# A change to a kernel

A Trainium2 kernel in raw Bass. Each change is traced through the code before it is run; then its result is given, and at the end why.

## The inputs

From the reference program:

~~~python
kernel_name = 'mk_adaln_ffn_d2_seqx_r8_b6c822'
~~~

The reference program's inputs, by name, type and shape:

~~~text
x: float32 [8, 256, 128]
cond_64: float32 [8, 64]
mask_BxS_bf1: bool [8, 256]
L0_cond_g_norm: float32 [128]
L0_cond_Wq: float32 [128, 1024]
L0_cond_Wkv: float32 [128, 128]
L0_cond_q_scale: float32 [64]
L0_cond_k_scale: float32 [64]
L0_cond_null_attn_bias: float32 [16]
L0_cond_w0: float32 [1, 128]
L0_cond_b0: float32 [128]
L0_cond_g0: float32 [128]
L0_cond_w1: float32 [128, 128]
L0_cond_b1: float32 [128]
L0_cond_g1: float32 [128]
L0_cond_w2: float32 [128, 16]
L0_cond_b2: float32 [16]
L0_cond_Wout: float32 [1024, 128]
L0_cond_g_out: float32 [128]
L0_ffn_Wr: float32 [128, 8]
L0_ffn_rb: float32 [8]
L0_ffn_W1: float32 [8, 128, 256]
L0_ffn_W2: float32 [8, 256, 128]
L0_ffn_W3: float32 [8, 128, 256]
L0_ffn_Ws1: float32 [128, 256]
L0_ffn_Ws2: float32 [256, 128]
L0_ffn_Ws3: float32 [128, 256]
L1_cond_wt: float32 [8, 128]
L1_cond_wg: float32 [8, 64]
L1_cond_w_gate: float32 [8, 128, 64]
L1_cond_w_up: float32 [8, 128, 64]
L1_cond_w_down: float32 [8, 64, 128]
L1_cond_sw_gate: float32 [128, 128]
L1_cond_sw_up: float32 [128, 128]
L1_cond_sw_down: float32 [128, 128]
L1_ffn_attn_mask: bool [512, 512]
L1_ffn_Wg: float32 [128, 16]
L1_ffn_Wq: float32 [16, 128, 64]
L1_ffn_bq: float32 [16, 64]
L1_ffn_Wkv: float32 [16, 128, 128]
L1_ffn_bkv: float32 [16, 128]
L1_ffn_Wo: float32 [16, 64, 128]
L1_ffn_bo: float32 [128]
L1_ffn_ln_g: float32 [128]
L1_ffn_ln_b: float32 [128]
~~~

## The kernel

This version passes the check below. Parts that the changes do not touch are left out, as marked.

~~~python
from contextlib import ExitStack
import concourse.bass as bass
from concourse import mybir
F32 = mybir.dt.float32
F32R = mybir.dt.float32r
I32 = mybir.dt.int32
BF16 = mybir.dt.bfloat16
U8 = mybir.dt.uint8
ALU = mybir.AluOpType
ACT = mybir.ActivationFunctionType
AX = mybir.AxisListType.X
P = 128
B, S, D = 8, 256, 128
T = S // P
HEADS, DH = 16, 64
PAIRS = HEADS // 2
GROUPS = HEADS // 4
HALF = HEADS // 2
E = 8
HID = 256
HC = HID // P
# ... lines 22 to 41 left out
NROWS = sum(n for _, n in ROWS)
# ... lines 43 to 47 left out
KT = S + 2
SB1, SB0 = 0, KT
SW = KT + P + 2
# ... lines 51 to 57 left out
LEAD = 3
# ... lines 59 to 62 left out
QROUNDS = 5
# ... lines 64 to 66 left out
def offsets(parts):
    at, out = 0, {}
# ... lines 69 to 72 left out
def parts(b):
    return {"att": 0 <= b < B, "pre": b < B - 1, "moe": 1 <= b <= B, "tail": b >= 2}
# ... lines 75 to 81 left out
        return sum(len(m_order(parts(i))) for i in range(-1, b))
    return b * len(M_ALL) + sum(len(m_order(parts(i))) for i in (-1, 0)) - len(M_ALL)
def m_use(name, b, has):
    return m_first(b) + m_order(has).index(name)
def d_use(name, m):
    return m * ND + D_ALL.index(name)
def each_reversed(ap):
    return bass.AP(ap.tensor, ap.offset + P - 1, [list(ap.ap[0]), [P, ap.free_size() // P], [-1, P]])
def wait(eng, sem, value):
    if isinstance(value, int) and value <= 0:
        return
    eng.wait_ge(sem, value)
class Steps:
    def __init__(self, eng, sem, per):
        self.eng, self.sem, self.per = eng, sem, per
    def start(self, b):
        self.b, self.k = b, 0
    def link(self, ins):
        self.k += 1
        ins.then_inc(self.sem, 1)
        self.eng.wait_ge(self.sem, self.b * self.per + self.k)
    def end(self):
        assert self.k == self.per, (self.k, self.per)
def build(nc, x_in, mask_in, split_in, down_in, rows_in, krows_in, cols_in, mats_in, sel_dram, rel_dram, out):
    with ExitStack() as ctx:
        def sb(name, shape, dt=F32):
            return ctx.enter_context(nc.sbuf_tensor(name, shape, dt))
        def sem(name):
            return ctx.enter_context(nc.semaphore(name))
        def bank(name):
            return ctx.enter_context(nc.psum_tensor(name, [P, 512], F32))
        bank_s = [bank("bank_s0"), bank("bank_s1")]
        bank_pt = bank("bank_pt")
        bank_pv = bank("bank_pv")
        bank_m = bank("bank_m")
# ... lines 117 to 122 left out
        bias_b = sb("bias_b", [P, HEADS, SW])
        mask_u8 = sb("mask_u8", [P, B, S], U8)
        mask_row, idle = sb("mask_row", [P, SW]), sb("idle", [P, HEADS + 2])
# ... lines 126 to 128 left out
        kscale = sb("kscale", [P, 1])
        cond_logit = sb("cond_logit", [P, B * E])
        null_out = sb("null_out", [P, D])
        xn = sb("xn", [P, T, D])
        xnT_hi, xnT_lo = sb("xnT_hi", [P, S], F32R), sb("xnT_lo", [P, S], F32R)
        q_raw = sb("q_raw", [P, T, HEADS * DH])
# ... lines 135 to 149 stand in the diff
        y_stat, y_mv = sb("y_stat", [P, T, 6]), sb("y_mv", [P, T, 2])
        y_var, y_rstd = sb("y_var", [P, T]), sb("y_rstd", [P, T])
        yT_hi, yT_lo = sb("yT_hi", [P, S], F32R), sb("yT_lo", [P, S], F32R)
        act_g = sb("act_g", [P, 512])
# ... lines 154 to 161 left out
        o_stat, o_mv = sb("o_stat", [P, T, 6]), sb("o_mv", [P, T, 2])
        o_var, o_rstd = sb("o_var", [P, T]), sb("o_rstd", [P, T])
        norm, resid = sb("norm", [P, T, D]), sb("resid", [P, T, D])
        rows = oT[:].rearrange("p a s -> p (a s)")[:, 0:NROWS]
# ... lines 166 to 172 stand in the diff
        hT = acc[:].rearrange("p t d -> p (t d)")
        rel = prob[0:HEADS, 3, 0:REL]
        nv_rep, nk_sq, nk_scale = yn[:, 0, :], acc[:, 0, :], acc[:, 1, 0:1]
        so, do, ro, ko, mo = offsets(SPLIT), offsets(DOWN), offsets(ROWS), offsets(KROWS), offsets(MATS)
        def piece(c):
            return HEAD + c * PIECE, min(HEAD + (c + 1) * PIECE, NSPLIT)
        def hi(name, a=0, n=None):
            at, size = so[name]
            return w_hi[:, at + a:at + a + (size if n is None else n)]
        def lo(name, a=0, n=None):
            at, size = so[name]
            return w_lo[:, at + a:at + a + (size if n is None else n)]
        def dn(name, i):
            return down[:, do[name][0] + i * D:do[name][0] + (i + 1) * D]
        def row(name):
            return rows[:, ro[name][0]:ro[name][0] + ro[name][1]]
# ... lines 189 to 194 left out
        ident = mat("ident")
        sel_in = probT[0:E].rearrange("p a s -> p (a s)")[:, 0:E // 2 * P]
        def mask_bias(engine, h):
            engine.tensor_tensor(bias_b[:, h, SB1:SB1 + S + 1], bias_all[:, h, :], mask_row[:, SB1:SB1 + S + 1], ALU.add)
            return engine.tensor_tensor(bias_b[:, h, SB0:SB0 + P + 1], bias_all[:, h, P:S + 1],
                                        mask_row[:, SB0:SB0 + P + 1], ALU.add)
        ld_small, ld_mats, ld_krows, ld_x0, ld_x = (sem(n) for n in ("ld_small", "ld_mats", "ld_krows", "ld_x0", "ld_x"))
        ld_mask, ld_down, ld_head = sem("ld_mask"), sem("ld_down"), sem("ld_head")
        ld_sel, ld_null = sem("ld_sel"), sem("ld_null")
        ld_piece = [sem(f"ld_piece{c}") for c in range(PIECES)]
        rel_stored, out_stored = sem("rel_stored"), sem("out_stored")
        bias_loaded = [sem(f"bias_loaded{g}") for g in range(GROUPS)]
        hi_split, lo_split = sem("hi_split"), sem("lo_split")
        head_hi, head_lo, sel_ready = sem("head_hi"), sem("head_lo"), sem("sel_ready")
        net_pe, net_act, net_dve, rel_ready = sem("net_pe"), sem("net_act"), sem("net_dve"), sem("rel_ready")
        set_pe, set_dve = sem("set_pe"), sem("set_dve")
        steps_norm, steps_route, steps_last = (sem(n) for n in ("steps_norm", "steps_route", "steps_last"))
        set_var, set_root = sem("set_var"), sem("set_root")
        steps_pre = sem("steps_pre")
        y_guarded, y_rooted, o_guarded, o_rooted = (sem(n) for n in ("y_guarded", "y_rooted", "o_guarded", "o_rooted"))
        sum_ready = sem("sum_ready")
# ... lines 216 to 223 stand in the diff
        r_stored, r_loaded, o_scaled = sem("r_stored"), sem("r_loaded"), sem("o_scaled")
        yn_ready = sem("yn_ready")
        g_full, act_ready, g_read = sem("g_full"), sem("act_ready"), sem("g_read")
        u_full, u_read = sem("u_full"), sem("u_read")
        w_hi_ready = sem("w_hi_ready")
        diff_ready, tanh_ready, w_ready = sem("diff_ready"), sem("tanh_ready"), sem("w_ready")
        resid_ready, norm_ready = sem("resid_ready"), sem("norm_ready")
        gain_ready, out_ready = sem("gain_ready"), sem("out_ready")
# ... lines 232 to 236 left out
        KT_ZEROED, NK_COLUMNS, NV_COPIED, COND_COPIED0, COND_COPIED1, LOGIT, SET = range(1, 8)
        @block.sync
        def _(sp):
            def spread_sums(i, b):
                n = 2 * b + i
                sp.wait_ge(m_free, m_use(f"RT{i}", b, parts(b)) + 1)
                wait(sp, r_loaded, 32 * n)
                if n == 0:
                    for g in range(GROUPS):
                        sp.wait_ge(bias_loaded[g], 16)
# ... lines 247 to 254 stand in the diff
                                 src).then_inc(r_loaded, 16)
            sp.dma_start(cols[:], cols_in).then_inc(ld_small, 16)
            net = ro["nk"][0]
            sp.dma_start(rows[:, 0:net], rows_in[0:net].partition_broadcast(P)).then_inc(ld_small, 16)
            x_v = x_in.rearrange("b (t p) d -> p (b t) d", p=P)
            sp.dma_start(x_sb[:, 0:T, :], x_v[:, 0:T, :]).then_inc(ld_x0, 16)
            sp.dma_start(mats[:], mats_in).then_inc(ld_mats, 16)
            sp.dma_start(stage_head, split_in[:, 0:HEAD]).then_inc(ld_head, 16)
            sp.dma_start(rows[:, net:NROWS], rows_in[net:NROWS].partition_broadcast(P)).then_inc(ld_null, 16)
            sp.dma_start(sel_in, sel_dram).then_inc(ld_sel, 16)
            sp.dma_start(mask_u8[:], mask_in.partition_broadcast(P)).then_inc(ld_mask, 16)
            sp.dma_start(krows[:], krows_in.partition_broadcast(P)).then_inc(ld_krows, 16)
            sp.dma_start(x_sb[:, T:B * T, :], x_v[:, T:B * T, :]).then_inc(ld_x, 16)
            sp.wait_ge(rel_ready, 1)
            sp.dma_start(rel_dram, rel).then_inc(rel_stored, 16)
            sp.wait_ge(rel_stored, 16)
            for g in range(GROUPS):
                band = bass.AP(rel_dram.tensor, 4 * g * REL, [[1, P], [REL, 4], [1, S]])
                sp.dma_start(bias_all[:, 4 * g:4 * g + 4, 0:S], band).then_inc(bias_loaded[g], 16)
            sp.dma_start(down[:], down_in).then_inc(ld_down, 16)
            for c in range(PIECES):
                if c >= 2:
                    sp.wait_ge(lo_split, c - 1)
                a, b = piece(c)
                sp.dma_start(stage[c % 2][:, 0:b - a], split_in[:, a:b]).then_inc(ld_piece[c], 16)
# ... lines 280 to 282 left out
            def store(m):
                sp.wait_ge(out_ready, m + 1)
                sp.dma_start(out_v[m], norm[:]).then_inc(out_stored, 16)
# ... lines 286 to 291 left out
            sp.wait_ge(out_stored, 16 * B)
        @block.tensor
        def _(pe):
            def split3(dst, a_hi, a_lo, b_hi, b_lo):
                nc.tensor.matmul(dst, a_hi, b_hi, start=True, stop=False)
                nc.tensor.matmul(dst, a_lo, b_hi, start=False, stop=False)
                return nc.tensor.matmul(dst, a_hi, b_lo, start=False, stop=True)
            def take_m(name, b, has):
                wait(pe, m_free, m_use(name, b, has))
# ... lines 301 to 321 stand in the diff
                wait(pe, pt_copied, n)
                p = prob[:, h % 4, :]
                nc.tensor.transpose(bank_pt[:, 0:P], p[:, SB0:SB0 + P], ident)
                nc.tensor.transpose(bank_pt[:, P:2 * P], p[:, SB1:SB1 + P], ident)
                nc.tensor.transpose(bank_pt[:, 2 * P:3 * P], p[:, SB1 + P:SB1 + 2 * P], ident).then_inc(pt_full, 1)
            def values(g, b):
                n = b * PAIRS + g
                pe.wait_ge(pt_copied, 2 * n + 2)
                if g == 0:
                    pe.wait_ge(val_ready, b + 1)
                wait(pe, o_copied, n)
                first, second = (probT[:, (2 * g + j) % 4, :] for j in range(2))
                low, high = bank_pv[0:DH, 0:S], bank_pv[DH:P, 0:S]
                nc.tensor.matmul(low, val[:, 0, :], first[:, 0:S], start=True, stop=False)
                nc.tensor.matmul(high, val[:, 0, :], second[:, 0:S], start=True, stop=False)
                nc.tensor.matmul(low[:, P:S], val[:, 1, :], first[:, S:S + P], start=False, stop=True)
                nc.tensor.matmul(high[:, P:S], val[:, 1, :], second[:, S:S + P], start=False,
                                 stop=True).then_inc(pv_done, 1)
            def sums_transpose(i, b, has):
                take_m(f"RT{i}", b, has)
                pe.wait_ge(sum_ready, 2 * b + i + 1)
                nc.tensor.transpose(bank_m[0:T * HALF, 0:P], r_sum[:, i],
                                    ident).then_inc(m_full, 1)
            def out_projection(b, has):
                take_m("WO", b, has)
                pe.wait_ge(o_scaled, 2 * b)
                for t in range(T):
                    for j in range(PAIRS):
                        mm = nc.tensor.matmul(bank_m[:, t * D:(t + 1) * D], oT[:, j, t * P:(t + 1) * P], dn("wout", j),
                                              start=(j == 0), stop=(j == PAIRS - 1))
                mm.then_inc(m_full, 1)
            def x_transposes(b, has):
                take_m("XT", b, has)
                pe.wait_ge(xn_ready, b + 2)
                for t in range(T):
                    mm = nc.tensor.transpose(bank_m[:, t * P:(t + 1) * P], xn[:, t, :], ident)
                mm.then_inc(m_full, 1)
            def q_round(r, b, has):
                take_m(f"Q{r}", b, has)
                t, c = r // 2, r % 2 * 512
                split3(bank_m[:], xnT_hi[:, t * P:(t + 1) * P], xnT_lo[:, t * P:(t + 1) * P],
                       hi("wq", c, 512), lo("wq", c, 512)).then_inc(m_full, 1)
            def kv_round(b, has):
                take_m("KV", b, has)
                for t in range(T):
                    mm = split3(bank_m[:, t * P:(t + 1) * P], xnT_hi[:, t * P:(t + 1) * P],
                                xnT_lo[:, t * P:(t + 1) * P], hi("wkv"), lo("wkv"))
                mm.then_inc(m_full, 1)
            def k_transposes(b, has):
                take_m("KT", b, has)
                pe.wait_ge(kn_ready, b + 2)
                for t in range(T):
                    mm = nc.tensor.transpose(bank_m[:, t * P:(t + 1) * P], kn[:, t, :], ident)
                mm.then_inc(m_full, 1)
            def take_d(name, m):
                wait(pe, d_free, d_use(name, m))
            def tok_transposes(name, src, ready, m):
# ... lines 379 to 381 left out
                for t in range(T):
                    mm = nc.tensor.transpose(bank_d[:, t * P:(t + 1) * P], src[:, t, :], ident)
                mm.then_inc(d_full, 1)
            def logits(name, weight, m):
                take_d(name, m)
                for t in range(T):
                    mm = split3(bank_d[:, t * E:(t + 1) * E], yT_hi[:, t * P:(t + 1) * P],
                                yT_lo[:, t * P:(t + 1) * P], hi(weight), lo(weight))
                mm.then_inc(d_full, 1)
            def gate_up(k, m):
                if k < X0:
                    parts = [(("w3", "w1"), (k * HC + c) * P) for c in range(HC)]
                else:
                    pairs = {X0: [X1 - 1], X0 + 1: [0, 1], X0 + 2: [2, 3]}[k]
                    parts = [(("mg", "mu"), j * P) for j in pairs]
                for side, (dst, read, full) in enumerate(((bank_g, g_read, g_full), (bank_u, u_read, u_full))):
                    wait(pe, read, m * NGU + k)
                    for c, (names, at) in enumerate(parts):
                        mm = split3(dst[:, c * S:(c + 1) * S], hi(names[side], at, P), lo(names[side], at, P),
                                    yT_hi[:], yT_lo[:])
                    mm.then_inc(full, 1)
            def expert_down(e, m):
                take_d(f"D{e}", m)
                pe.wait_ge(u_read, m * NGU + e + 1)
                for t in range(T):
                    for c in range(HC):
                        h0 = (e % 2) * 512 + c * S + t * P
                        mm = nc.tensor.matmul(bank_d[:, t * D:(t + 1) * D], hid[:, h0:h0 + P], dn("w2", e * HC + c),
                                              start=(c == 0), stop=(c == HC - 1))
                mm.then_inc(d_full, 1)
            def weight_transposes(m):
                take_d("WT", m)
                pe.wait_ge(w_ready, 2 * m + 2)
                for t in range(T):
                    mm = nc.tensor.transpose(bank_d[0:E, t * P:(t + 1) * P], w_tok[:, t, :], ident)
                mm.then_inc(d_full, 1)
            def weight_rows(r, m):
                take_d(f"WB{r}", m)
                for j in range(2):
                    dst, pair = bank_d[:, j * S:(j + 1) * S], sel[:, (2 * r + j) * P:(2 * r + j + 1) * P]
                    nc.tensor.matmul(dst, pair, wT_hi[:], start=True, stop=False)
                    mm = nc.tensor.matmul(dst, pair, wT_lo[:], start=False, stop=True)
                mm.then_inc(d_full, 1)
            def layer1_down(m):
                take_d("DOWN", m)
                for t in range(T):
                    for j in range(X1):
                        mm = nc.tensor.matmul(bank_d[:, t * D:(t + 1) * D], hid[:, j * S + t * P:j * S + (t + 1) * P],
                                              dn("wd", j), start=(j == 0), stop=(j == X1 - 1))
                mm.then_inc(d_full, 1)
            def turn(b, has):
                att, pre, moe, tail = (has[n] for n in ("att", "pre", "moe", "tail"))
                m, m1 = b - 1, b - 2
                for h in range(HEADS):
# ... lines 436 to 446 stand in the diff
                        k_transposes(b, has)
                    if isinstance(b, int) and b == 1 and h == 6:
                        pe.wait_ge(lo_split, PIECES)
# ... lines 450 to 456 left out
                    if pre and h == 1:
# ... lines 458 to 461 left out
                    if moe and h == 0:
                        values(PAIRS - 1, m)
# ... lines 464 to 493 left out
            def hidden_transposes(layer):
                pe.wait_ge(net_dve, (HS0, HS1)[layer])
                for t in range(2):
                    mm = nc.tensor.transpose(bank_pt[:, t * P:(t + 1) * P], hs[:, t, :], ident)
                mm.then_inc(net_pe, 1)
            first = parts(-1)
# ... lines 500 to 503 left out
            for t in range(2):
                mm = nc.tensor.matmul(bank_pv[:, t * D:(t + 1) * D], hT[:, t * P:(t + 1) * P], mat("w1m"),
                                      start=True, stop=True)
            mm.then_inc(net_pe, 1)
            pe.wait_ge(head_lo, 1)
            for r in range(4):
                q_round(r, -1, first)
            hidden_transposes(1)
            kv_round(-1, first)
# ... lines 513 to 515 left out
            nc.tensor.transpose(bank_s[1][:, 0:P], row("nk"), ident).then_inc(set_pe, 1)
            nc.tensor.transpose(bank_d[:, 0:P], row("nv"), ident).then_inc(set_pe, 1)
            for half, dst in enumerate((bank_u, bank_g)):
                for i in range(4):
                    b0 = (4 * half + i) * DH
                    mm = nc.tensor.transpose(dst[0:DH, i * P:(i + 1) * P], row("cond")[:, b0:b0 + DH], ident)
# ... lines 522 to 531 stand in the diff
                                      start=True, stop=True)
            mm.then_inc(set_pe, 1)
            pe.wait_ge(ld_down, 16)
            for j in range(PAIRS):
                mm = nc.tensor.matmul(bank_u[:, 0:D], nv_rep, dn("wout", j), start=(j == 0), stop=(j == PAIRS - 1))
            mm.then_inc(set_pe, 1)
            for b in range(B + 2):
                if b == 1:
                    pe.wait_ge(set_dve, SET)
                    pe.wait_ge(sel_ready, 1)
                turn(b, parts(b))
        @block.scalar
        def _(act):
            def split_hi(c):
                act.wait_ge(ld_piece[c], 16)
                a, b = piece(c)
                nc.scalar.activation(w_hi[:, a:b], stage[c % 2][:, 0:b - a], ACT.Copy).then_inc(hi_split, 1)
            def net_tanh(layer):
                act.wait_ge(net_dve, (TANH0_IN, TANH1_IN)[layer])
                nc.scalar.activation(hs, hb, ACT.Tanh, scale=0.5).then_inc(net_act, 1)
# ... lines 552 to 558 stand in the diff
                    i = nc.scalar.activation(dst, src, ACT.Copy, scale=scale)
# ... lines 560 to 571 stand in the diff
                    act.wait_ge(m_full, m_use("WO", b, has) + 1)
                nc.scalar.activation(oT[:, g, :].rearrange("p (t s) -> p t s", t=T), each_reversed(bank_pv[:, 0:S]),
                                     ACT.Copy).then_inc(o_copied, 1)
            def copy_sums(i, b, has):
                act.wait_ge(m_full, m_use(f"RT{i}", b, has) + 1)
                wait(act, r_stored, 16 * (2 * b + i - 1))
                nc.scalar.activation(rT[:, i, :], each_reversed(bank_m[0:T * HALF, 0:P]).rearrange("p a s -> p (a s)"),
                                     ACT.Copy).then_inc(m_free, 1)
            def copy_x(b, has):
                copy_m("XT", b, has, xnT_hi[:], col("g_norm")).then_inc(m_hi, 1)
            def copy_q_round(r, b, has):
                if r == 0:
                    wait(act, qn_ready, (b + 1) * GROUPS)
                copy_m(f"Q{r}", b, has, q_raw[:, r // 2, r % 2 * 512:(r % 2 + 1) * 512]).then_inc(m_free, 1)
            def copy_kv(b, has):
                wait(act, val_ready, b + 1)
# ... lines 588 to 596 stand in the diff
                p = prob[:, h % 4, :]
                for t, (at, w) in enumerate(((SB0, P + 1), (SB1, S + 1))):
                    i = nc.scalar.activation(p[:, at:at + w], p[:, at:at + w], ACT.Exp, scale=-1.0,
                                             bias=s_min[:, h % 4, t:t + 1], accum_out=s_sum[:, t, h:h + 1])
                i.then_inc(p_ready, 1)
            def copy_pt(h, b):
                n = b * HEADS + h
                act.wait_ge(pt_full, n + 1)
                wait(act, pv_done, n // 2 - 1)
                nc.scalar.activation(probT[:, h % 4, :], bank_pt[:, 0:3 * P], ACT.Copy).then_inc(pt_copied, 1)
            def gate_act(k, m):
                n = m * NGU + k
                act.wait_ge(g_full, n + 1)
                wait(act, g_read, n)
                w = S if k == X0 else 512
                if k < X0:
                    i = nc.scalar.activation(act_g[:, 0:w], bank_g[:, 0:w], ACT.Tanh, scale=0.5)
# ... lines 614 to 616 left out
            def copy_hi(name, scale, m):
                act.wait_ge(d_full, d_use(name, m) + 1)
                nc.scalar.activation(yT_hi[:], bank_d[:, 0:S], ACT.Copy, scale=scale).then_inc(d_hi, 1)
            def route_tanh(i, m):
                act.wait_ge(diff_ready, 2 * m + i + 1)
                nc.scalar.activation(ldiff[:], ldiff[:], ACT.Tanh, scale=1.0 if i == 0 else 0.5).then_inc(tanh_ready, 1)
            def turn(b, has):
                att, pre, moe, tail = (has[n] for n in ("att", "pre", "moe", "tail"))
                m, m1 = b - 1, b - 2
                for h in range(HEADS):
# ... lines 627 to 634 left out
                    if pre and h == 12:
# ... lines 636 to 640 left out
                    if tail:
# ... lines 642 to 645 left out
                        if h == 3:
                            act.wait_ge(d_full, d_use("WT", m1) + 1)
                            nc.scalar.activation(wT_hi[:], bank_d[0:E, 0:S], ACT.Copy).then_inc(w_hi_ready, 1)
                        if h in (1, 2, 3):
                            gate_act(X0 + h - 1, m1)
                    if moe and 6 < h < 6 + X0:
# ... lines 652 to 659 stand in the diff
                        copy_q(FIRST_PAIRS_AT[h], b + 1, b, has)
                    if tail and h == 5:
                        act.wait_ge(d_full, d_use("DOWN", m1) + 1)
                        wait(act, out_stored, 16 * m1)
                        nc.scalar.activation(norm[:].rearrange("p t d -> p (t d)"), bank_d[:, 0:T * D],
                                             ACT.Copy).then_inc(d_free, 1)
                    if pre and h in Q_AT:
                        copy_q_round(Q_AT[h], b, has)
                    if pre and h == 6:
# ... lines 669 to 671 left out
                    if att and h >= 5 and h % 2 == 1:
                        copy_o(h // 2 - 1, b, has)
                    if att and h in (6, 14):
                        copy_sums(h // 8, b, has)
                    ahead = h + LEAD
                    if att and ahead < HEADS:
                        exps(ahead, b)
                    if pre and ahead >= HEADS:
                        exps(ahead - HEADS, b + 1)
                    if piece_at(b, h) is not None:
                        split_hi(piece_at(b, h))
            first = parts(-1)
# ... lines 684 to 686 left out
            nc.scalar.activation(w_hi[:, 0:HEAD], stage_head, ACT.Copy).then_inc(head_hi, 1)
            nc.scalar.activation(sel[:], sel_in, ACT.Copy).then_inc(sel_ready, 1)
            copy_x(-1, first)
            copy_q_round(0, -1, first)
            net_tanh(1)
            for r in range(1, 4):
# ... lines 693 to 708 stand in the diff
        def _(pool):
            def inverse_root(y, x):
                return nc.gpsimd.tensor_tensor(y, x, minus_half[:, 0:x.shape[1]], ALU.pow)
            def split_lo(c):
                pool.wait_ge(hi_split, c + 1)
                a, b = piece(c)
                nc.gpsimd.tensor_tensor(w_lo[:, a:b], stage[c % 2][:, 0:b - a], w_hi[:, a:b].bitcast(F32),
                                        ALU.subtract).then_inc(lo_split, 1)
            def batch_mask(h, b, done=1):
                wait(pool, s_read, b * HEADS + h + 1)
                if h == 0:
                    pool.wait_ge(mask_ready, b + 2)
                mask_bias(nc.gpsimd, h).then_inc(batch_bias, done)
            def square(k, b, has):
# ... lines 723 to 730 stand in the diff
                else:
                    src = kv_raw[:, :, 0:DH]
                    dst = sq[:, k % 2, 0:T * DH].rearrange("p (t d) -> p t d", t=T)
                nc.gpsimd.tensor_tensor(dst, src, src, ALU.mult).then_inc(sq_ready, 1)
# ... lines 735 to 750 stand in the diff
                o = oT[:, i * PAIRS // 2:(i + 1) * PAIRS // 2, :]
                nc.gpsimd.tensor_tensor(o, o, r_rep[:], ALU.mult).then_inc(o_scaled, 1)
            def turn(b, has):
                for h in range(HEADS):
                    if has["moe"] and h == 0:
                        scale_o(1, b - 1)
                    if has["att"] and h == 11:
# ... lines 758 to 765 stand in the diff
                            square(Q_AT[h - 1], b, has)
                        if h == 7:
                            square(4, b, has)
# ... lines 769 to 774 left out
                    if has["tail"] and h == 1:
                        pool.wait_ge(d_free, d_use("X1T", b - 2))
                        wait(pool, out_ready, b - 2)
                        nc.gpsimd.tensor_tensor(resid[:], acc[:], krow("ln_b")[:, None, :].broadcast_to([P, T, D]),
                                                ALU.add).then_inc(resid_ready, 1)
                    if has["tail"] and h == 15:
                        pool.wait_ge(norm_ready, b - 1)
                        nc.gpsimd.tensor_tensor(norm[:], norm[:], krow("ln_g")[:, None, :].broadcast_to([P, T, D]),
# ... lines 783 to 786 left out
                    if piece_at(b, h) is not None:
                        split_lo(piece_at(b, h))
            first = parts(-1)
# ... lines 790 to 796 left out
            nc.gpsimd.tensor_tensor(w_lo[:, 0:HEAD], stage_head, w_hi[:, 0:HEAD].bitcast(F32),
                                    ALU.subtract).then_inc(head_lo, 1)
            for k in range(QROUNDS):
                square(k, -1, first)
                if k == 0:
# ... lines 802 to 808 stand in the diff
            for h in range(HEADS // 2):
                if h % 4 == 0:
                    pool.wait_ge(bias_loaded[h // 4], 16)
                if h == HEADS // 2 - 1:
                    pool.wait_ge(half_bias, 2)
# ... lines 814 to 821 stand in the diff
        def _(dve):
            V = nc.vector
            chain = Steps(dve, sem("steps_set"), 0)
            chain.start(0)
# ... lines 826 to 829 left out
            def rsqrt_begin(steps, y, x, tmp):
                steps.link(V.tensor_scalar(y.bitcast(I32), x.bitcast(I32), -0.5, RSQRT_MAGIC, ALU.mult, ALU.add))
                steps.link(V.tensor_tensor(tmp, y, y, ALU.mult))
                steps.link(V.scalar_tensor_tensor(out=tmp, in0=tmp, scalar=-0.5, in1=x, op0=ALU.mult, op1=ALU.mult))
                steps.link(V.scalar_tensor_tensor(out=y, in0=tmp, scalar=1.5, in1=y, op0=ALU.add, op1=ALU.mult))
            def rsqrt_end(steps, y, x, tmp):
                steps.link(V.tensor_tensor(tmp, y, y, ALU.mult))
                steps.link(V.scalar_tensor_tensor(out=tmp, in0=tmp, scalar=HALLEY_A, in1=x, op0=ALU.mult, op1=ALU.mult))
                steps.link(V.scalar_tensor_tensor(out=tmp, in0=tmp, scalar=HALLEY_B, in1=tmp, op0=ALU.add, op1=ALU.mult))
                steps.link(V.scalar_tensor_tensor(out=y, in0=tmp, scalar=1.875, in1=y, op0=ALU.add, op1=ALU.mult))
            def carry_wait(at):
                V.memset(idle[:, at:at + 1], 0.0)
            def score_min(h, b):
                n = b * HEADS + h
                dve.wait_ge(s_full, n + 1)
                dve.wait_ge(batch_bias, n + 1)
                wait(dve, pt_full, n - 3)
# ... lines 847 to 851 left out
                i.then_inc(s_read, 1)
# ... lines 853 to 857 left out
            def take_output(b, has):
                use = m_use("WO", b, has)
                dve.wait_ge(m_full, use + 1)
                V.tensor_tensor(yn[:], bank_m[:, 0:T * D].rearrange("p (t d) -> p t d", t=T),
                                null_out[:, None, :].broadcast_to([P, T, D]), ALU.add).then_inc(m_free, 1)
            def output_stats(b, has):
                norm_steps.start(b - 1)
                dve.wait_ge(m_free, m_use("WO", b, has) + 1)
# ... lines 866 to 880 left out
            def take_mask(b):
                wait(dve, batch_bias, (b + 1) * HEADS)
# ... lines 883 to 891 left out
            def x_low(b):
                dve.wait_ge(m_hi, b + 2)
                V.scalar_tensor_tensor(out=xnT_lo[:], in0=bank_m[:, 0:S], scalar=col("g_norm"),
                                       in1=xnT_hi[:].bitcast(F32), op0=ALU.mult, op1=ALU.subtract).then_inc(m_free, 1)
            def sum_squares(k, b):
                dve.wait_ge(sq_ready, (b + 1) * QROUNDS + k + 1)
                if k < 4:
                    dst, n = ss[:, k * E:(k + 1) * E], 512
                else:
                    dst, n = ss[:, T * HEADS:T * HEADS + T], T * DH
                V.tensor_reduce(dst, sq[:, k % 2, 0:n].rearrange("p (h d) -> p h d", d=DH), AX,
                                ALU.add).then_inc(ss_ready, 1)
            def inverse_norms(b):
                dve.wait_ge(ss_ready, (b + 2) * QROUNDS)
                pre_steps.start(b + 1)
                pre_steps.link(V.tensor_scalar(ss[:], ss[:], 1e-24, None, ALU.max))
                rsqrt_begin(pre_steps, rn[:], ss[:], rn_tmp[:])
            def normalise_k(b):
                rsqrt_end(pre_steps, rn[:], ss[:], rn_tmp[:])
                pre_steps.end()
                for t in range(T):
                    i = V.tensor_scalar(kn[:, t, :].rearrange("p (c d) -> p c d", c=2),
# ... lines 914 to 927 stand in the diff
                                ALU.subtract).then_inc(val_ready, 1)
            def token_low(name, i, scale, m):
                dve.wait_ge(d_hi, 2 * m + i + 1)
                V.scalar_tensor_tensor(out=yT_lo[:], in0=bank_d[:, 0:S], scalar=scale, in1=yT_hi[:].bitcast(F32),
                                       op0=ALU.mult, op1=ALU.subtract).then_inc(d_free, 1)
            def route_begin(i, m):
                route_steps.start(2 * m + i)
                each = [P, T, E]
                use = d_use(f"LOG{i}", m)
                dve.wait_ge(d_full, use + 1)
                src = bank_d[:, 0:T * E].rearrange("p (t e) -> p t e", t=T)
                if i == 0:
                    V.tensor_scalar(lg[:], src, SCALE_R0, None, ALU.mult).then_inc(d_free, 1)
                    dve.wait_ge(d_free, use + 1)
                    route_steps.link(V.tensor_tensor(cand[:, :, 0:E], lg[:], krow("rb")[:, None, :].broadcast_to(each),
                                                     ALU.add))
                else:
                    V.tensor_tensor(lg[:], src, cond_logit[:, bass.ds(m * E, E)][:, None, :].broadcast_to(each),
                                    ALU.add).then_inc(d_free, 1)
                    dve.wait_ge(d_free, use + 1)
                    route_steps.link(V.tensor_scalar(cand[:, :, 0:E], lg[:], 1.0, None, ALU.mult))
                carry_wait(HEADS)
                for t in range(T):
                    first = V.max(out=top8[:, t, :], in_=cand[:, t, 0:E])
# ... lines 952 to 972 left out
            def gate_up(k, m):
# ... lines 974 to 978 left out
                at = k % 2 * 512 if k < X0 else {X0: 4 * S, X0 + 1: 0, X0 + 2: 512}[k]
# ... lines 980 to 990 left out
            def add_expert(e, m):
                use = d_use(f"D{e}", m)
                dve.wait_ge(d_full, use + 1)
                wait(dve, d_free, use)
                if e == 0:
                    dve.wait_ge(w_ready, 2 * m + 1)
                    wait(dve, resid_ready, m)
                for t in range(T):
                    before = x_sb[:, m * T + t, :] if e == 0 else acc[:, t, :]
                    scale = w_tok[:, t, e:e + 1] if e < E else 0.5
# ... lines 1001 to 1003 left out
            def weights_low(m):
                dve.wait_ge(w_hi_ready, m + 1)
                V.tensor_tensor(wT_lo[:], bank_d[0:E, 0:S], wT_hi[:].bitcast(F32), ALU.subtract).then_inc(d_free, 1)
# ... lines 1007 to 1023 left out
            def last_scale(m):
                dve.wait_ge(o_rooted, m + 1)
                for t in range(T):
                    i = V.tensor_scalar(norm[:, t, :], norm[:, t, :], o_mv[:, t, 0:1], o_rstd[:, t:t + 1],
                                        ALU.subtract, ALU.mult)
                i.then_inc(norm_ready, 1)
            def turn(b, has):
                att, pre, moe, tail = (has[n] for n in ("att", "pre", "moe", "tail"))
                m, m1 = b - 1, b - 2
                for h in range(HEADS):
                    if pre and h == 0:
                        normalise_x(b)
                    if pre and h == 1:
                        x_low(b)
                    if att and h in (5, 13):
                        invert_sums(h // 8, b)
                    if moe and h == 3:
# ... lines 1041 to 1048 stand in the diff
                        if h == 3:
                            weights_low(m1)
                        if h in (1, 2, 3):
                            gate_up(X0 + h - 1, m1)
                    if moe and 6 < h < 6 + X0:
                        gate_up(h - 6, m)
                    ahead = h + LEAD
                    if att and ahead < HEADS:
                        score_min(ahead, b)
                    if pre and ahead >= HEADS:
                        score_min(ahead - HEADS, b + 1)
                    if att and h == 0:
# ... lines 1061 to 1097 left out
            def bias_layer(layer, early, *meanwhile):
# ... lines 1099 to 1121 left out
                V.tensor_tensor(hb, hb, row(f"g{layer}")[:, None, :].broadcast_to(both), ALU.mult).then_inc(net_dve, 1)
# ... lines 1123 to 1130 left out
            def x_stats(a, b, begin=True, end=True):
                if begin:
                    for i in range(a, b):
                        stat = V.bn_stats(x_stat[:, i, :], x_sb[:, i, :])
                    chain.link(stat)
                    for i in range(a, b):
                        stat = V.bn_aggr(x_mv[:, i, :], x_stat[:, i, :])
                    chain.link(stat)
# ... lines 1139 to 1146 left out
                normalise_x(-1)
            def null_key():
                V.tensor_tensor(kscale[:], col("q_scale"), col("k_scale"), ALU.mult)
                dve.wait_ge(ld_null, 16)
# ... lines 1151 to 1158 stand in the diff
                       lambda: sum_squares(2, -1))
            dve.wait_ge(net_pe, HW2)
            V.memset(rel[:, S:REL], BIG)
            V.tensor_scalar(rel[:, 0:S], bank_pv[0:HEADS, 0:S], col("b2", HEADS), -1.0, ALU.add,
                            ALU.mult).then_inc(rel_ready, 1)
            V.memset(mask_row[:, S:S + 2], 0.0)
            V.memset(mask_row[:, SB0 + P:SW], 0.0)
# ... lines 1166 to 1170 left out
            for k in range(3, QROUNDS):
                sum_squares(k, -1)
            inverse_norms(-1)
            normalise_k(-1)
# ... lines 1175 to 1186 stand in the diff
                dve.wait_ge(set_pe, COND_T0 + half)
                V.tensor_copy(cond_rep[:, 4 * half:4 * half + 4, :],
                              src[0:DH, :].rearrange("p (b n) -> p b n", b=4)).then_inc(set_dve, 1)
            dve.wait_ge(mask_ready, 1)
# ... lines 1191 to 1199 left out
            V.tensor_copy(cond_logit[:], bank_d[:, 0:B * E]).then_inc(set_dve, 1)
            x_stats(T, B * T, begin=False)
            dve.wait_ge(set_pe, NULL_OUT)
            V.tensor_copy(null_out[:], bank_u[:, 0:D]).then_inc(set_dve, 1)
            for b in range(B + 2):
                turn(b, parts(b))
def kernel(**inputs):
# ... lines 1207 to 1225 left out
    rows = c([i["L0_cond_w0"][0], i["L0_cond_b0"], i["L0_cond_g0"], i["L0_cond_b1"], i["L0_cond_g1"],
# ... lines 1227 to 1245 left out
~~~

## The check

Each version is built for the chip and then run in the instruction-level simulator with its race detector on. The run must end, and the outputs must be finite and agree with the reference within bounds. A version can fail by a data race, a semaphore race, a deadlock, NaN or inf, wrong values, a read of memory that it has not written, or a refusal by the build. The simulator fills memory that was never written with NaN and refuses most reads of bytes that still belong to an earlier tile. The race detector takes semaphore waits and drains, with what follows from them, as order. Queue order serves between TensorE's matmuls and transposes, except in the row-tile case below; on another engine it does not order a compute instruction's write after an earlier compute instruction's read, whatever the distance. It also counts as data races, when nothing orders them, two engines on one PSUM bank and 32-partition quadrant, reads included; two matmuls from different row tiles of one tiling mode into one bank and quadrant; and two Pool instructions in which different Q7 cores both read or both write the same 16 partitions, the cores being counted from each operand's start partition. A wait on an engine's compute instruction covers its earlier compute instructions. Most reads of SBUF or PSUM bytes last written under another tensor's name are refused, padding included.

## Change 1, to the kernel above

~~~diff
--- before.py
+++ after.py
@@ -135,15 +135,16 @@
         kv_raw = sb("kv_raw", [P, T, 2 * DH])
         sq = sb("sq", [P, 2, 512])
         ss, rn, rn_tmp = sb("ss", [P, NSUM]), sb("rn", [P, NSUM]), sb("rn_tmp", [P, NSUM])
-        qn = sb("qn", [P, T, HEADS, 2 * DH])
+        qn = sb("qn", [P, T, HEADS * DH])
         kn = sb("kn", [P, T, P])
         val = sb("val", [P, T, DH])
-        kT_hi, kT_lo = sb("kT_hi", [P, SW], F32R), sb("kT_lo", [P, SW], F32R)
-        qT = sb("qT", [P, 2, 2, S], F32R)
+        kT = sb("kT", [P, SW])
+        qT = sb("qT", [P, 2, S])
         prob = sb("prob", [P, 4, SW])
         s_min, s_sum = sb("s_min", [P, 4, T]), sb("s_sum", [P, T, HEADS])
         probT = sb("probT", [P, 4, 3 * P])
         r_sum = sb("r_sum", [P, 2, T * HALF])
+        r_rep = sb("r_rep", [P, PAIRS // 2, S])
         rT = sb("rT", [T * HALF, 2, P])
         oT = sb("oT", [P, PAIRS, S])
         yn = sb("yn", [P, T, D])
@@ -166,7 +167,6 @@
         later = bias_b[:].rearrange("p h w -> p (h w)")
         stage_head = later[:, 0:HEAD]
         cond_rep = probT[0:DH].rearrange("p a s -> p (a s)")[:, 4 * P:4 * P + B * P].rearrange("p (b n) -> p b n", b=B)
-        r_rep = sq[:].rearrange("p a s -> p (a s)").rearrange("p (g s) -> p g s", s=S)
         r_dram = bass.AP(rel_dram.tensor, 0, [[REL, T * HALF], [1, P]])
         stage = [hid[:, 0:PIECE], hid[:, PIECE:2 * PIECE]]
         hb, hs = (act_g[:, i * 2 * D:(i + 1) * 2 * D].rearrange("p (t d) -> p t d", t=2) for i in range(2))
@@ -216,8 +216,8 @@
         m_full, m_free, m_hi = sem("m_full"), sem("m_free"), sem("m_hi")
         d_full, d_free, d_hi = sem("d_full"), sem("d_free"), sem("d_hi")
         xn_ready, sq_ready, ss_ready = sem("xn_ready"), sem("sq_ready"), sem("ss_ready")
-        qm_ready, qh_ready, qn_ready = sem("qm_ready"), sem("qh_ready"), sem("qn_ready")
-        kn_ready, val_ready, k_hi = sem("kn_ready"), sem("val_ready"), sem("k_hi")
+        qn_ready = sem("qn_ready")
+        kn_ready, val_ready = sem("kn_ready"), sem("val_ready")
         batch_bias, mask_ready, half_bias = sem("batch_bias"), sem("mask_ready"), sem("half_bias")
         s_full, s_read, p_ready = sem("s_full"), sem("s_read"), sem("p_ready")
         pt_full, pt_copied, pv_done, o_copied = sem("pt_full"), sem("pt_copied"), sem("pv_done"), sem("o_copied")
@@ -247,8 +247,6 @@
                 sp.dma_start(r_dram, rT[:, i, :]).then_inc(r_stored, 16)
                 sp.wait_ge(r_stored, 16 * (n + 1))
                 wait(sp, o_scaled, n)
-                if i == 0 and parts(b)["pre"]:
-                    sp.wait_ge(ss_ready, (b + 2) * QROUNDS)
                 for j in range(2):
                     src = bass.AP(rel_dram.tensor, j * HALF * REL, [[0, DH], [REL, HALF], [1, P]])
                     sp.dma_start(r_rep[j * DH:(j + 1) * DH].rearrange("p g (t s) -> p (g t) s", t=T),
@@ -301,21 +299,20 @@
             def q_transposes(p, bq, b, has):
                 take_m(f"QP{p}", b, has)
                 pe.wait_ge(qn_ready, bq * GROUPS + p // 2 + 1)
-                for j in range(2):
-                    for t in range(T):
-                        mm = nc.tensor.transpose(bank_m[:, (j * T + t) * P:(j * T + t + 1) * P], qn[:, t, 2 * p + j, :],
-                                                 ident)
+                for t in range(T):
+                    mm = nc.tensor.transpose(bank_m[:, t * P:(t + 1) * P], qn[:, t, p * P:(p + 1) * P], ident)
                 mm.then_inc(m_full, 1)
-            def scores(h, bq, use=None):
-                if use is not None:
-                    pe.wait_ge(m_free, use + 1)
-                wait(pe, s_read, bq * HEADS + h - 1)
-                q = qT[:, h // 2 % 2, h % 2, :]
-                for t, (at, w) in enumerate(((SB0, P + 2), (SB1, S + 2))):
-                    dst = bank_s[h % 2][:, at:at + w]
-                    nc.tensor.matmul(dst, q[:, t * P:(t + 1) * P], kT_hi[:, at:at + w], start=True, stop=False)
-                    mm = nc.tensor.matmul(dst, q[:, t * P:(t + 1) * P], kT_lo[:, at:at + w], start=False, stop=True)
-                mm.then_inc(s_full, 1)
+            def scores(g, bq, use):
+                pe.wait_ge(m_free, use + 1)
+                wait(pe, s_read, bq * HEADS + 2 * g)
+                q = qT[:, g % 2, :]
+                for t, (at, w) in enumerate(((SB0, P + 1), (SB1, S + 1))):
+                    for j in range(2):
+                        rows = slice(j * DH, (j + 1) * DH)
+                        mm = nc.tensor.matmul(bank_s[j][:, at:at + w], q[rows, t * P:(t + 1) * P], kT[rows, at:at + w],
+                                              start=True, stop=True)
+                        if t == T - 1:
+                            mm.then_inc(s_full, 1)
             def p_transposes(h, b):
                 n = b * HEADS + h
                 pe.wait_ge(p_ready, n + 1)
@@ -436,11 +433,11 @@
                     if att and h == 0:
                         q_transposes(2, b, b, has)
                     ahead = h + LEAD
-                    if att and ahead < HEADS:
-                        scores(ahead, b, m_use(f"QP{ahead // 2}", b, has) if ahead % 2 == 0 else None)
-                    if pre and ahead >= HEADS:
-                        n = ahead - HEADS
-                        scores(n, b + 1, m_use(("KT", "QP1")[n // 2], b, has) if n % 2 == 0 else None)
+                    if att and ahead < HEADS and ahead % 2 == 0:
+                        scores(ahead // 2, b, m_use(f"QP{ahead // 2}", b, has))
+                    if pre and ahead >= HEADS and ahead % 2 == 0:
+                        n = (ahead - HEADS) // 2
+                        scores(n, b + 1, m_use(("KT", "QP1")[n], b, has))
                     if moe and h == 3:
                         out_projection(b, has)
                     if pre and h == 12:
@@ -522,10 +519,10 @@
                 mm.then_inc(set_pe, 1)
             q_transposes(0, 0, -1, first)
             k_transposes(-1, first)
+            pe.wait_ge(set_dve, NK_COLUMNS)
             scores(0, 0, m_use("KT", -1, first))
-            scores(1, 0)
             q_transposes(1, 0, -1, first)
-            scores(2, 0, m_use("QP1", -1, first))
+            scores(1, 0, m_use("QP1", -1, first))
             pe.wait_ge(set_dve, COND_COPIED1)
             for b in range(B):
                 mm = nc.tensor.matmul(bank_d[:, b * E:(b + 1) * E], cond_rep[:, b, :], mat("wg")[0:DH, :],
@@ -552,7 +549,9 @@
             def copy_m(name, b, has, dst, scale=None):
                 u = m_use(name, b, has)
                 wait(act, m_full, u + 1)
-                src = each_reversed(bank_m[:]) if name[0:2] == "QP" else bank_m[:, 0:dst.free_size()]
+                src = bank_m[:, 0:dst.free_size()]
+                if name[0:2] == "QP":
+                    src = each_reversed(src)
                 if scale is None:
                     i = nc.scalar.activation(dst, src, ACT.Copy)
                 else:
@@ -560,12 +559,7 @@
                 return i
             def copy_q(p, bq, b, has):
                 wait(act, s_full, bq * HEADS + 2 * p - 2)
-                copy_m(f"QP{p}", b, has, qT[:, p % 2, :, :].rearrange("p j (t s) -> p (j t) s", t=T)).then_inc(m_free, 1)
-            def q_high(g, b):
-                act.wait_ge(qm_ready, (b + 1) * GROUPS + g + 1)
-                nc.scalar.activation(qn[:, :, 4 * g:4 * g + 4, 0:DH].bitcast(F32R),
-                                     q_raw[:, :, 4 * g * DH:4 * (g + 1) * DH].rearrange("p t (h d) -> p t h d", d=DH),
-                                     ACT.Copy).then_inc(qh_ready, 1)
+                copy_m(f"QP{p}", b, has, qT[:, p % 2, :].rearrange("p (t s) -> p t s", t=T)).then_inc(m_free, 1)
             def copy_o(g, b, has):
                 act.wait_ge(pv_done, b * PAIRS + g + 1)
                 if g == 0 and has["moe"]:
@@ -588,9 +582,9 @@
                 copy_m("KV", b, has, kv_raw[:].rearrange("p t n -> p (t n)")).then_inc(m_free, 1)
             def copy_k(b, has):
                 wait(act, s_full, (b + 1) * HEADS)
-                copy_m("KT", b, has, kT_hi[:, SB1:SB1 + S], kscale[:, 0:1])
-                nc.scalar.activation(kT_hi[:, SB0:SB0 + P], bank_m[:, 0:P], ACT.Copy,
-                                     scale=kscale[:, 0:1]).then_inc(k_hi, 1)
+                copy_m("KT", b, has, kT[:, SB1:SB1 + S], kscale[:, 0:1])
+                nc.scalar.activation(kT[:, SB0:SB0 + P], bank_m[:, 0:P], ACT.Copy,
+                                     scale=kscale[:, 0:1]).then_inc(m_free, 1)
             def exps(h, b):
                 n = b * HEADS + h
                 act.wait_ge(s_read, n + 1)
@@ -652,8 +646,6 @@
                         gate_act(h - 6, m)
                     if att:
                         copy_pt(h, b)
-                    if pre and 10 <= h < 10 + GROUPS:
-                        q_high(h - 10, b)
                     if att and h in PAIRS_AT:
                         copy_q(PAIRS_AT[h], b, b, has)
                     if pre and h in FIRST_PAIRS_AT:
@@ -693,16 +685,12 @@
                 copy_q_round(r, -1, first)
             copy_kv(-1, first)
             act.wait_ge(set_dve, KT_ZEROED)
-            q_high(0, -1)
             copy_q(0, 0, -1, first)
             copy_k(-1, first)
             copy_q(1, 0, -1, first)
-            q_high(1, -1)
             exps(0, 0)
             exps(1, 0)
-            q_high(2, -1)
             exps(2, 0)
-            q_high(3, -1)
             for b in range(B + 2):
                 turn(b, parts(b))
         @block.gpsimd
@@ -723,8 +711,6 @@
                 name = f"Q{k}" if k < 4 else "KV"
                 pool.wait_ge(m_free, m_use(name, b, has) + 1)
                 wait(pool, ss_ready, (b + 1) * QROUNDS + k - 1)
-                if k == 0:
-                    wait(pool, o_scaled, 2 * b)
                 if k < 4:
                     src = q_raw[:, k // 2, k % 2 * 512:(k % 2 + 1) * 512]
                     dst = sq[:, k % 2, :]
@@ -735,16 +721,12 @@
             def normalise_q(g, b, has):
                 if g == 0:
                     pool.wait_ge(steps_pre, (b + 2) * PRE_STEPS)
-                q = q_raw[:, :, 4 * g * DH:4 * (g + 1) * DH].rearrange("p t (h d) -> p t h d", d=DH)
+                if g == GROUPS - 1 and b >= 0:
+                    pool.wait_ge(m_full, m_use("QP7", b, has) + 1)
+                q, normed = (x[:, :, 4 * g * DH:4 * (g + 1) * DH].rearrange("p t (h d) -> p t h d", d=DH) for x in (q_raw, qn))
                 inverse = rn[:, 0:T * HEADS].rearrange("p (t h) -> p t h", t=T)[:, :, 4 * g:4 * g + 4]
-                nc.gpsimd.tensor_tensor(q, q, inverse[:, :, :, None].broadcast_to([P, T, 4, DH]),
-                                        ALU.mult).then_inc(qm_ready, 1)
-            def q_low(g, b):
-                pool.wait_ge(qh_ready, (b + 1) * GROUPS + g + 1)
-                heads = qn[:, :, 4 * g:4 * g + 4, :]
-                nc.gpsimd.tensor_tensor(heads[:, :, :, DH:2 * DH],
-                                        q_raw[:, :, 4 * g * DH:4 * (g + 1) * DH].rearrange("p t (h d) -> p t h d", d=DH),
-                                        heads[:, :, :, 0:DH], ALU.subtract).then_inc(qn_ready, 1)
+                nc.gpsimd.tensor_tensor(normed, q, inverse[:, :, :, None].broadcast_to([P, T, 4, DH]),
+                                        ALU.mult).then_inc(qn_ready, 1)
             def scale_o(i, b):
                 pool.wait_ge(o_copied, b * PAIRS + (i + 1) * PAIRS // 2)
                 pool.wait_ge(r_loaded, 32 * (2 * b + i + 1))
@@ -758,8 +740,6 @@
                         scale_o(0, b)
                     if has["pre"]:
                         batch_mask(h, b)
-                        if 10 <= h < 10 + GROUPS:
-                            q_low(h - 10, b)
                         if 9 <= h < 9 + GROUPS:
                             normalise_q(h - 9, b, has)
                         if h - 1 in Q_AT:
@@ -802,7 +782,6 @@
                     pool.wait_ge(set_var, NET1_VAR)
                     inverse_root(y_rstd[:], y_var[:]).then_inc(set_root, 1)
             normalise_q(0, -1, first)
-            q_low(0, -1)
             pool.wait_ge(set_var, X_VAR)
             inverse_root(x_rstd[:, T:B * T], x_var[:, T:B * T]).then_inc(set_root, 1)
             pool.wait_ge(head_lo, 1)
@@ -814,8 +793,6 @@
                 batch_mask(h, -1, 1 if h < HEADS // 2 - 1 else 1 + HEADS // 2)
                 if h in (0, 2, 4):
                     normalise_q(h // 2 + 1, -1, first)
-                if h in (1, 3, 5):
-                    q_low(h // 2 + 1, -1)
             for b in range(B + 2):
                 turn(b, parts(b))
         @block.vector
@@ -914,14 +891,6 @@
                                         kv_raw[:, t, None, 0:DH].broadcast_to([P, 2, DH]),
                                         rn[:, T * HEADS + t:T * HEADS + t + 1], None, ALU.mult)
                 i.then_inc(kn_ready, 1)
-            def key_low(at, keys, scale=kscale):
-                cs = slice(at, at + keys.free_size())
-                return V.scalar_tensor_tensor(out=kT_lo[0:DH, cs], in0=keys, scalar=scale[0:DH, 0:1],
-                                              in1=kT_hi[0:DH, cs].bitcast(F32), op0=ALU.mult, op1=ALU.subtract)
-            def k_low(b):
-                dve.wait_ge(k_hi, b + 2)
-                key_low(SB1, bank_m[0:DH, 0:S])
-                key_low(SB0, bank_m[0:DH, 0:P]).then_inc(m_free, 1)
             def shift_values(b):
                 wait(dve, pv_done, b * PAIRS)
                 V.tensor_tensor(val[:], kv_raw[:, :, DH:2 * DH], krow("nv_row")[:, None, :].broadcast_to([P, T, DH]),
@@ -1041,8 +1010,6 @@
                         take_output(b, has)
                     if moe and h == 6:
                         token_low("YT", 0, col("g_out"), m)
-                    if pre and h == 12:
-                        k_low(b)
                     if tail:
                         if h == 0:
                             token_low("X1T", 1, 1.0, m1)
@@ -1151,8 +1118,7 @@
                 chain.link(V.tensor_tensor(nk_sq, row("nk"), row("nk"), ALU.mult))
                 V.tensor_scalar(kscale[:], kscale[:], -SCALE_QK, None, ALU.mult)
                 chain.link(V.tensor_reduce(ss[:, NSUM - 1:NSUM], nk_sq[:, 0:DH], AX, ALU.add))
-            V.memset(kT_hi[:].bitcast(F32), 0.0)
-            V.memset(kT_lo[:].bitcast(F32), 0.0).then_inc(set_dve, 1)
+            V.memset(kT[:], 0.0).then_inc(set_dve, 1)
             dve.wait_ge(ld_small, 32)
             bias_layer(0, lambda: None, first_stats, first_tokens, lambda: x_low(-1))
             bias_layer(1, null_key, lambda: sum_squares(0, -1), lambda: sum_squares(1, -1),
@@ -1175,12 +1141,10 @@
             chain.link(V.tensor_tensor(nk_scale, kscale[:], rn[:, NSUM - 1:NSUM], ALU.mult))
             dve.wait_ge(set_pe, NK_T)
             for at in (S, SB0 + P):
-                chain.link(V.tensor_scalar(kT_hi[:, at:at + 1], bank_s[1][:, 0:1], nk_scale, None, ALU.mult))
-                low = key_low(at, bank_s[1][0:DH, 0:1], nk_scale)
-            low.then_inc(set_dve, 1)
+                i = V.tensor_scalar(kT[:, at:at + 1], bank_s[1][:, 0:1], nk_scale, None, ALU.mult)
+            i.then_inc(set_dve, 1)
             dve.wait_ge(ld_x, 16)
             x_stats(T, B * T, end=False)
-            k_low(-1)
             dve.wait_ge(set_pe, NV_T)
             V.tensor_copy(nv_rep, bank_d[:, 0:P]).then_inc(set_dve, 1)
             for half, src in enumerate((bank_u, bank_g)):
~~~

### Trace

1. Hunks in order.
- Buffers: `qn` becomes `[P, T, HEADS * DH]`; `kT_hi`/`kT_lo` become one F32 `kT`; `qT` becomes `[P, 2, S]` F32; `r_rep` gets its own tensor and its view over `sq` goes.
- Semaphores `qm_ready`, `qh_ready`, `k_hi` go.
- SP drops its `ss_ready` wait before loading `r_rep`.
- PE: `q_transposes` fills 256 columns of `bank_m`; `scores(g, ...)` does two heads from partition halves into `bank_s[0]` and `bank_s[1]`; calls move to even `ahead`; setup gains a wait on `NK_COLUMNS`.
- ACT: `copy_m`, `copy_q`, `copy_k` change; `q_high` goes; `copy_k` increments `m_free`.
- Pool: `square` drops the `o_scaled` wait; `normalise_q` writes `qn` and gains a wait on QP7; `q_low` goes.
- DVE: `key_low`, `k_low` go; one memset of `kT`; the null-key columns go into `kT`.

2. Space. `qn` falls from 16 KiB to 8 KiB per partition, `qT` from 4 to 2 KiB, and one 388-column tensor goes. `r_rep` adds 4 KiB. The sum falls.

3. Layout of the scores. `qn[:, t, p * P:(p + 1) * P]` holds heads 2p and 2p+1, so after the transpose partitions 0-63 are head 2p and 64-127 head 2p+1. `normalise_k` writes the key twice (`c=2`), so `kT` holds the same key in both halves. Is `kscale` equal in both halves? The old code multiplied the low part of q, on partitions 64-127, by `kT_hi` rows 64-127, which needed the same key and scale there; the null row likewise. `copy_m` reverses 2 blocks of 128 into a `[P, 2, 128]` view of `qT`, so the sizes agree.

4. Row tiles. `q[rows, ...]` and `kT[rows, ...]` start at partition 0 or 64 with K=64 and both are fp32; the Trainium skill allows row tiles at 0/32/64/96. Do two row tiles meet in one bank? j=0 always writes `bank_s[0]` and j=1 always `bank_s[1]`. Each output is a single `start=True, stop=True` matmul, and the second clears only bits, not the data at 258..386. Both lie in one 2 KiB bank.

5. `s_full`. The t=1 matmuls of j=0 and j=1 each add 1, so head 2g gives 16b+2g+1 and head 2g+1 the next. Could j=1 finish before j=0, so that `s_full >= n + 1` is met by the wrong one? The Trainium skill's TensorE page says matmuls start and end in program order, even when packed in tiles. Head 2g's wait therefore covers both j=0 matmuls. Some doubt stays over how the detector treats increments from two row tiles.

6. Reuse of `bank_s`. `scores(g)` waits for `s_read >= 16b + 2g`, so heads up to 2g-1 are read and both banks are free. For g=0 of b=1 that is 16, all of batch 0. While DVE reads `bank_s[0]` for head 2g, PE may write only `bank_s[1]`.

7. `qT` and `kT` reuse. `copy_q(p)` waits for `s_full` 16b+2p-2: for p=2 it is 2, pair 0 done in both halves, slot 0 free. For p=0 of the next batch it is 16(b+1)-2, pair 6 done. `copy_k` waits for `s_full` (b+1)*16, so no score of batch b still reads `kT`. Its second activation increments `m_free`, once per KT use as `k_low` did, after both reads of `bank_m`. `scores(0, b+1)` waits for that use.

8. Setup of `kT`. The memset brings `set_dve` to 1, and ACT waits for `KT_ZEROED` before `copy_k`. DVE writes columns 256 and 386 after a `chain.link` that covers the memset, reading `bank_s[1][:, 0:1]`, and raises `set_dve` to 2. Would `scores(0, 0, ...)` overwrite `bank_s[1]` early or read unwritten null columns? `pe.wait_ge(set_dve, NK_COLUMNS)` closes both. DVE needs only `NK_T` from PE there, issued earlier, so there is no cycle. `kscale` reaches ACT through `kn_ready`, `k_transposes` and `m_full`.

9. Widths. Matmuls write P+1 and S+1 columns; `mask_bias` and `exps` use those widths. The body of `score_min` is left out; `bias_b` is filled only to those widths, which gives no reason for reading column 257 or 387.

10. `qn`: Pool now writes what PE reads. In turn b, `normalise_q(g)` runs at h=9+g, after `batch_mask(h, b)`, which waits for `s_read` 16b+h+1.
- h=9, g=0: heads 0-3 were transposed for scores long read.
- h=10, g=1: QP3 precedes head 6, already read.
- h=11, g=2: head 11 read means `scores(5)` ran after QP5 was freed, so heads 8-11 are free.
- h=12, g=3: head 12 covers QP6 only. Is QP7 open? The added `m_full` wait on QP7 closes it. QP7 feeds `scores(7)` at PE h=11 and needs nothing of Pool h=12.

At b=-1 there is no earlier reader.

11. `q_raw`, `rn`, `sq`. `copy_q_round(0, b)` waits for `qn_ready` (b+1)*4, now four Pool increments per turn as before. The next squares follow `normalise_q` on Pool, and DVE waits for them before it rewrites `rn`. For k=0, `square` waits only for `ss_ready` (b+1)*5-1, while slot 0 was last read by reduction k=4, number (b+1)*5. The removed `o_scaled` wait makes this worth asking. Pool's previous `normalise_q(0)` waited for `steps_pre`, reached only after `inverse_norms` waited for `ss_ready` (b+1)*5. That closes it.

12. `r_rep`. The two DMAs fill partitions 0-63 and 64-127, 8 rows of 128 each: every byte. SP waits for `o_scaled >= n` before load n, and `scale_o` waits for `r_loaded` 32(n+1). With `sq` separate, the removed waits protected nothing else.

13. Deadlock. For odd h PE now needs heads up to h+2, which DVE does in slot h-1; formerly slot h-2 sufficed. At h=15, `scores(1, b+1)` waits for heads 0 and 1, DVE slots 13 and 14; `score_min(1, b+1)` needs heads through 13 transposed, earlier on PE. At setup `scores(1, 0)` waits for `s_read` 2 ahead of the conditioning matmuls; the DVE lines holding those `score_min` calls are left out. `scores(0)` already supplies both heads, so nothing printed closes a cycle.

14. Weighing. No fault is found. The riskiest new access is Pool's write of `qn` against PE's QP7 read, closed by `pool.wait_ge(m_full, m_use("QP7", b, has) + 1)`. Next comes the overwrite of `bank_s[1]` at setup, closed by the `NK_COLUMNS` wait. What remains is the treatment of the two row-tile increments and the tighter slots. The forecast is a pass.

Verdict before the run: it passes the check (chance of passing: 84 in 100).

### Result

The version passed the check. It also gave the right result on a Trainium2 chip.

## Why change 1 passed

A near version failed with a data race:

~~~text
RaceCondition: Single-core race (core 0)
READ(kT) without proper synchronization with prior op WRITE(kT) which is DVE instruction #65, but this READ is only synchronized with DVE instructions through #62.
Prior Instruction I-6982 : DVE TensorScalarPtr out=[dt.float32@kT_set+386:[[388, 128], [1, 1]]] in=[dt.float32@bank_s1_set:[[512, 128], [1, 1]], dt.float32@acc_set+128:[[256, 128], [1, 1]]] op0=AluOpType.mult reverse0=False op1=AluOpType.bypass reverse1=False apply_transpose=False is_tensor_scalar_addr=False is_scalar_tensor_tensor=False is_tensor_tensor_scan=False negate_second_output=False  update:S[set_dve]++1
[cut]
~~~

From that version to this one:

~~~diff
--- before.py
+++ after.py
@@ -520,4 +520,5 @@
             q_transposes(0, 0, -1, first)
             k_transposes(-1, first)
+            pe.wait_ge(set_dve, NK_COLUMNS)
             scores(0, 0, m_use("KT", -1, first))
             q_transposes(1, 0, -1, first)
~~~

The likeliest break was the null-key columns of `kT`. Before the change, `k_low(-1)` ran on DVE after the null columns were written, and its last `key_low` raised `m_free`. The wait `pe.wait_ge(m_free, use + 1)` for the KT use therefore also covered those columns, because a wait on an engine's compute instruction covers its earlier compute instructions, a rule the check states.

Now `copy_k` raises `m_free` from ACT. ACT waits for `KT_ZEROED` and for the transposed keys, but for neither of the DVE instructions that write the null key into columns 256 and 386; the memset behind `KT_ZEROED` only zeroes them. `scores(0, 0, ...)` reads both: its spans are 258..386 and 0..256. The added `pe.wait_ge(set_dve, NK_COLUMNS)` orders them; DVE raises `set_dve` to 2 on the second write, and a wait on it covers the first.

The near version lacks only that line. Its message names the write `kT_set+386`, with `S[set_dve]++1`, as DVE instruction #65, while the read was synchronized only through #62. The reader is not printed; it is likely the first `scores` matmul that takes column 386. That wait also orders DVE's reads of `bank_s[1]` before the scores overwrite it.

The trace in hindsight. Step 8 decided it: it asks about "unwritten null columns" and closes on the `NK_COLUMNS` wait. It does not say that the moved `m_free` increment is what made the wait necessary. Step 14 places the QP7 write first and names this wait only for the `bank_s[1]` overwrite. 

The pass settles, for the checker, step 5's doubt over increments from two row tiles and step 13's over the tighter slots. The right result on the chip agrees for that run. Step 9 on `score_min`, and step 13 on its setup calls, rested on left-out lines.

To carry over. When a change moves a semaphore increment from one engine to another, list every earlier read and write on the old engine that a wait on it also covered, and check that each is still ordered before the access that conflicts with it.
